# Separate transpose path for the pooled V chunks through DRAM, and a new place in the step schedule for the x/K flips, `load_b` and one of the attention operand sums

A Trainium2 kernel in Tile, reviewed for correctness before it was run.

## The reference

~~~python
import numpy as np
import jax
import jax.numpy as jnp
def _softmax(x, axis=-1):
    return jax.nn.softmax(x, axis=axis)
def _gelu(x):
    return jax.nn.gelu(x, approximate=True)
def _silu(x):
    return jax.nn.silu(x)
def _sigmoid(x):
    return jax.nn.sigmoid(x)
def _layernorm(x, axis=-1, eps=1e-5):
    m = jnp.mean(x, axis=axis, keepdims=True)
    v = jnp.var(x, axis=axis, keepdims=True)
    return (x - m) / jnp.sqrt(v + eps)
def _scatter_add(tgt, idx, src, axis=0):
    return tgt.at[idx].add(src)
def _segment_sum(src, seg, n):
    return jax.ops.segment_sum(src, seg, n)
kernel_name = 'mk_conv_seq_d2_conv_nchw512_ba0c9a'
def setup_inputs(seed: int = 0):
    np.random.seed(seed)
    _w = jnp.asarray
    def _rec_inputs():
        import jax
        import jax.numpy as jnp
        _gk = jax.random.key(seed)
        x = -0.0003929 + 0.9999 * jax.random.normal(jax.random.fold_in(_gk, 1), (8, 512, 64, 64), jnp.float32)
        return x
    x = _rec_inputs()
    def _L0_conv_setup():
        import jax, jax.numpy as jnp
        import numpy as np
        B, C, H, W = (8, 512, 64, 64)
        K = 8
        def conv1x1(x, w, b):
            return jnp.einsum('bchw,oc->bohw', x, w) + b[None, :, None, None]
        def maxpool2x2(x):
            b, c, h, w = x.shape
            return x.reshape(b, c, h // 2, 2, w // 2, 2).max(axis=(3, 5))
        key = jax.random.key(seed)
        ks = jax.random.split(key, 9)
        Cqk, Cv = (C // K, C // 2)
        sc = lambda fan_in: 1.0 / np.sqrt(fan_in)
        return {'x': jax.random.normal(ks[0], (B, C, H, W), jnp.float32), 'Wf': jax.random.normal(ks[1], (Cqk, C), jnp.float32) * sc(C), 'bf': jnp.zeros((Cqk,), jnp.float32), 'Wg': jax.random.normal(ks[2], (Cqk, C), jnp.float32) * sc(C), 'bg': jnp.zeros((Cqk,), jnp.float32), 'Wh': jax.random.normal(ks[3], (Cv, C), jnp.float32) * sc(C), 'bh': jnp.zeros((Cv,), jnp.float32), 'Wv': jax.random.normal(ks[4], (C, Cv), jnp.float32) * sc(Cv), 'bv': jnp.zeros((C,), jnp.float32), 'gamma': jnp.float32(0.5)}
    _L0_conv_all = _L0_conv_setup()
    _L0_conv_in = {k: v for k, v in _L0_conv_all.items() if k in ('Wf', 'bf', 'Wg', 'bg', 'Wh', 'bh', 'Wv', 'bv', 'gamma', )}
    del _L0_conv_all
    def _L1_conv_setup():
        import jax, jax.numpy as jnp
        import numpy as np
        PARAM = 10.0
        EPS = 1e-10
        def delu(x):
            return PARAM * jax.nn.relu(x) + jnp.exp(PARAM * jnp.minimum(x, 0.0))
        key = jax.random.key(seed)
        ks = jax.random.split(key, 8)
        B, C, H, W = (8, 512, 64, 64)
        d = C // 8
        x = jax.random.normal(ks[0], (B, C, H, W), dtype=jnp.float32)
        wq = jax.random.normal(ks[1], (d, C), dtype=jnp.float32) * 0.02
        bq = jnp.zeros((d,), dtype=jnp.float32)
        wk = jax.random.normal(ks[2], (d, C), dtype=jnp.float32) * 0.02
        bk = jnp.zeros((d,), dtype=jnp.float32)
        wv = jax.random.normal(ks[3], (C, C), dtype=jnp.float32) * 0.02
        bv = jnp.zeros((C,), dtype=jnp.float32)
        gamma = jnp.zeros((1,), dtype=jnp.float32) + 0.5
        return {'x': x, 'wq': wq, 'bq': bq, 'wk': wk, 'bk': bk, 'wv': wv, 'bv': bv, 'gamma': gamma}
    _L1_conv_all = _L1_conv_setup()
    _L1_conv_in = {k: v for k, v in _L1_conv_all.items() if k in ('wq', 'bq', 'wk', 'bk', 'wv', 'bv', 'gamma', )}
    del _L1_conv_all
    return {
        "x": x,
        "L0_conv_Wf": _L0_conv_in["Wf"],
        "L0_conv_bf": _L0_conv_in["bf"],
        "L0_conv_Wg": _L0_conv_in["Wg"],
        "L0_conv_bg": _L0_conv_in["bg"],
        "L0_conv_Wh": _L0_conv_in["Wh"],
        "L0_conv_bh": _L0_conv_in["bh"],
        "L0_conv_Wv": _L0_conv_in["Wv"],
        "L0_conv_bv": _L0_conv_in["bv"],
        "L0_conv_gamma": _L0_conv_in["gamma"],
        "L1_conv_wq": _L1_conv_in["wq"],
        "L1_conv_bq": _L1_conv_in["bq"],
        "L1_conv_wk": _L1_conv_in["wk"],
        "L1_conv_bk": _L1_conv_in["bk"],
        "L1_conv_wv": _L1_conv_in["wv"],
        "L1_conv_bv": _L1_conv_in["bv"],
        "L1_conv_gamma": _L1_conv_in["gamma"],
    }
def reference(x, L0_conv_Wf, L0_conv_bf, L0_conv_Wg, L0_conv_bg, L0_conv_Wh, L0_conv_bh, L0_conv_Wv, L0_conv_bv, L0_conv_gamma, L1_conv_wq, L1_conv_bq, L1_conv_wk, L1_conv_bk, L1_conv_wv, L1_conv_bv, L1_conv_gamma):
    import jax
    import jax.numpy as jnp
    def _L0_conv_ref(x, Wf, bf, Wg, bg, Wh, bh, Wv, bv, gamma):
        import jax, jax.numpy as jnp
        import numpy as np
        B, C, H, W = (8, 512, 64, 64)
        K = 8
        def conv1x1(x, w, b):
            return jnp.einsum('bchw,oc->bohw', x, w) + b[None, :, None, None]
        def maxpool2x2(x):
            b, c, h, w = x.shape
            return x.reshape(b, c, h // 2, 2, w // 2, 2).max(axis=(3, 5))
        b, c, h, w = x.shape
        f = conv1x1(x, Wf, bf).reshape(b, c // K, h * w)
        g = maxpool2x2(conv1x1(x, Wg, bg))
        v = maxpool2x2(conv1x1(x, Wh, bh))
        hwp = h // 2 * (w // 2)
        g = g.reshape(b, c // K, hwp)
        v = v.reshape(b, c // 2, hwp)
        s = jnp.einsum('bcn,bcm->bnm', f, g)
        beta = jax.nn.softmax(s, axis=-1)
        o = jnp.einsum('bcm,bnm->bcn', v, beta).reshape(b, c // 2, h, w)
        return gamma * conv1x1(o, Wv, bv) + x
    def _L1_conv_ref(x, wq, bq, wk, bk, wv, bv, gamma):
        import jax, jax.numpy as jnp
        import numpy as np
        PARAM = 10.0
        EPS = 1e-10
        def delu(x):
            return PARAM * jax.nn.relu(x) + jnp.exp(PARAM * jnp.minimum(x, 0.0))
        B, C, H, W = x.shape
        N = H * W
        xf = x.reshape(B, C, N)
        Q = jnp.einsum('dc,bcn->bdn', wq, xf) + bq[None, :, None]
        K = jnp.einsum('dc,bcn->bdn', wk, xf) + bk[None, :, None]
        V = jnp.einsum('ec,bcn->ben', wv, xf) + bv[None, :, None]
        Qf = delu(Q).transpose(0, 2, 1)
        Kf = delu(K)
        KV = jnp.einsum('bmn,bcn->bmc', Kf, V)
        norm = 1.0 / jnp.einsum('bnd,bd->bn', Qf, jnp.sum(Kf, axis=-1) + EPS)
        attn = jnp.einsum('bnd,bdc,bn->bcn', Qf, KV, norm)
        attn = attn.reshape(B, C, H, W)
        return x + gamma[0] * attn
    def _gn(v, G=32, eps=1e-5):
        B_, C_, H_, W_ = v.shape
        g = v.reshape(B_, G, C_ // G, H_, W_)
        m = jnp.mean(g, axis=(2, 3, 4), keepdims=True)
        s = jnp.var(g, axis=(2, 3, 4), keepdims=True)
        return ((g - m) / jnp.sqrt(s + eps)).reshape(v.shape)
    def _ln_c(v, eps=1e-6):
        m = jnp.mean(v, axis=1, keepdims=True)
        s = jnp.var(v, axis=1, keepdims=True)
        return (v - m) / jnp.sqrt(s + eps)
    def _ln_t(v, eps=1e-5):
        m = jnp.mean(v, axis=-1, keepdims=True)
        s = jnp.var(v, axis=-1, keepdims=True)
        return (v - m) / jnp.sqrt(s + eps)
    def _to_tokens(v):
        B_, C_, H_, W_ = v.shape
        return v.reshape(B_, C_, H_ * W_).transpose(0, 2, 1)
    def _from_tokens(t, like):
        B_, C_, H_, W_ = like.shape
        return t.transpose(0, 2, 1).reshape(B_, C_, H_, W_)
    x = _L0_conv_ref(x, L0_conv_Wf, L0_conv_bf, L0_conv_Wg, L0_conv_bg, L0_conv_Wh, L0_conv_bh, L0_conv_Wv, L0_conv_bv, L0_conv_gamma)
    x = _L1_conv_ref(x, L1_conv_wq, L1_conv_bq, L1_conv_wk, L1_conv_bk, L1_conv_wv, L1_conv_bv, L1_conv_gamma)
    return x
~~~

## The kernel before

This version read memory that it had not written, or went out of bounds:

~~~text
RuntimeError: Attempt to read data for sbuf tensor xf_55_16958 (id: 2141) accessed memory that's potentially conflicting with
  - xf_54_16745 (line 445, id: 2117)
~~~

Parts that the change does not touch are left out, as marked.

~~~python
from contextlib import ExitStack
import concourse.bass as bass
import concourse.tile as tile
from concourse import mybir
from concourse._compat import with_exitstack
from concourse.masks import make_identity
F32 = mybir.dt.float32
AF = mybir.ActivationFunctionType
ALU = mybir.AluOpType
AX = mybir.AxisListType
PARAM = 10.0
EPS = 1e-10
P = 128
QP = 32
CH = 512
SAFE = 1e27
@with_exitstack
def tile_two_attention_blocks(
    ctx: ExitStack,
    tc: tile.TileContext,
    x: bass.AP,
    WfT: bass.AP,
# ... lines 23 to 38 left out
):
    nc = tc.nc
    B, C, H, W = x.shape
    N = H * W
    D = WfT.shape[1]
    CV = WhT.shape[1]
    KT = C // P
    VT = CV // P
    NCHUNK = N // CH
    M = N // 4
    MT = M // P
    NT = CH // P
    TOTAL = B * NCHUNK
    HN = CH // 2
# ... lines 53 to 55 left out
    const = ctx.enter_context(tc.tile_pool(name="const", bufs=1))
    w_p = const.tile([P, 20, P], F32, name="w_p")
    b_fg = const.tile([P, 1], F32, name="b_fg")
    b_h = const.tile([P, VT], F32, name="b_h")
    w_v = const.tile([P, VT, C], F32, name="w_v")
    b_v0 = const.tile([P, KT], F32, name="b_v0")
    g0 = const.tile([P, 1], F32, name="g0")
    w_kqk = const.tile([P, KT, 3 * D], F32, name="w_kqk")
    b_kq = const.tile([P, 2], F32, name="b_kq")
    b_v1 = const.tile([P, C], F32, name="b_v1")
    g1 = const.tile([P, 1], F32, name="g1")
    ident = const.tile([P, P], F32, name="ident")
    make_identity(nc, ident)
    two = const.tile([P, D], F32, name="two")
    nc.gpsimd.tensor_tensor(two, ident[:, 0:D], ident[:, D : 2 * D], ALU.add)
    ones = const.tile([P, P], F32, name="ones")
    nc.gpsimd.memset(ones, 1.0)
    kk = const.tile([P, CH], F32, name="kk")
    kb = const.tile([P, P], F32, name="kb")
    nc.gpsimd.memset(kb, 0.0)
    gb_v0 = const.tile([P, KT], F32, name="gb_v0")
    b10_kq = const.tile([P, 2], F32, name="b10_kq")
    def winograd_weights(name, a11, a12, a21, a22, shape):
        t = const.tile([P, 4] + shape, F32, name=name)
# ... lines 80 to 124 left out
    def load_late():
# ... lines 126 to 139 left out
        nc.sync.dma_start(out=b_v1, in_=bv1.rearrange("(o c) -> o c", o=1).to_broadcast([P, C]))
        nc.sync.dma_start(out=g1, in_=gamma1.to_broadcast([P, 1]))
    def prepare_late(i):
        if i == 0:
            nc.gpsimd.tensor_scalar(w_v, w_v, g0, None, ALU.mult)
        elif i < 5:
            form_w_v7(i)
        else:
            nc.vector.tensor_scalar(gb_v0, b_v0, g0, None, ALU.mult)
            nc.vector.tensor_scalar(b10_kq, b_kq, PARAM, None, ALU.mult)
            nc.vector.tensor_scalar(b_v1, b_v1, g1, None, ALU.mult)
    chk = const.tile([P, 2, TOTAL], F32, name="chk")
    def half(e):
        return slice(e * D, (e + 1) * D)
    def run(ctx, general):
        xa = ctx.enter_context(tc.tile_pool(name="xa", bufs=1))
        xb = ctx.enter_context(tc.tile_pool(name="xb", bufs=1))
        yc = ctx.enter_context(tc.tile_pool(name="yc", bufs=2))
        image = ctx.enter_context(tc.tile_pool(name="image", bufs=2))
        qpool = ctx.enter_context(tc.tile_pool(name="qpool", bufs=5))
        work1 = ctx.enter_context(tc.tile_pool(name="work1", bufs=1))
        work = ctx.enter_context(tc.tile_pool(name="work", bufs=2))
        temp = ctx.enter_context(tc.tile_pool(name="temp", bufs=7))
        turned = ctx.enter_context(tc.tile_pool(name="turned", bufs=1))
        small = ctx.enter_context(tc.tile_pool(name="small", bufs=4))
        rows = ctx.enter_context(tc.tile_pool(name="rows", bufs=2, space=bass.MemoryType.DRAM))
        spilled = ctx.enter_context(tc.tile_pool(name="spilled", bufs=12, space=bass.MemoryType.DRAM))
        psum = ctx.enter_context(tc.tile_pool(name="psum", bufs=1, space=bass.MemoryType.PSUM))
        ring = {"next": 0, "of": (0, 8), "steady": False}
        def bank(name, tag=None):
            if tag is None:
                first, n = ring["of"]
                tag = f"m{first + ring['next'] % n}"
                ring["next"] += 1
            return psum.tile([P, CH], F32, tag=tag, name=name)
        def fixed(i, late=None):
            if ring["steady"]:
                return f"m{i}"
            return None if late is None or ring["of"] == (0, 8) else f"m{late}"
        def wide(name, i):
            return bank(name, f"m{4 + i}" if ring["of"] == (0, 4) and i < 4 else None)
        def scratch(name):
            return temp.tile([P, CH], F32, tag="t", name=name)
        if not general:
            w_fg = work1.tile([P, VT, CH], F32, tag="o", name="w_fg").rearrange("p v n -> p (v n)")
# ... lines 185 to 187 left out
            w_h = work1.tile([P, 2, CH], F32, tag="r", name="w_h").rearrange("p i n -> p (i n)")
            w_h = w_h.rearrange("p (k n) -> p k n", k=KT)
            nc.scalar.dma_start(out=w_h, in_=WhT.rearrange("(k p) o -> p k o", p=P))
            nc.scalar.dma_start(out=b_fg[0:D], in_=bf.rearrange("(p o) -> p o", o=1))
            nc.scalar.dma_start(out=b_fg[D : 2 * D], in_=bg.rearrange("(p o) -> p o", o=1))
            nc.scalar.dma_start(out=b_h, in_=bh.rearrange("(k p) -> p k", p=P))
        def blocks(name, tag):
            return work1.tile([P, 4, HN], F32, tag=tag, name=name)
        LEAD = NCHUNK + 1
        V_RUN = CV // NT
        V_AT = CH
        K_AT = CH + V_RUN
        WIDE = K_AT + P
        x_a, x_b = {}, {}
        def load_a(a):
            b, j = divmod(a, NCHUNK)
            if a == LEAD - 2:
                x_a[a] = xb.tile([P, KT, CH], F32, tag="xb", name=f"xa_{a}")
            elif a < LEAD - 2 and a % 3 < 2:
                if a == 0:
                    x_a["early"] = work1.tile([P, 2, KT, CH], F32, tag="E", name="x_early")
                x_a[a] = x_a["early"][:, a % 3]
            else:
                x_a[a] = xa.tile([P, KT, CH], F32, tag="xa", name=f"xa_{a}")
            if a == 0:
                for k in range(KT):
                    nc.sync.dma_start(out=x_a[a][:, k, :], in_=xr[b, :, k, bass.ts(j, CH)])
            else:
                if a == 1 and not general:
                    nc.gpsimd.tensor_copy(x_a[a][0:1, 0, 0:1], w_fg[0:1, 0, 2 * D - 1 : 2 * D])
                nc.sync.dma_start(out=x_a[a], in_=xr[b, :, :, bass.ts(j, CH)])
        def waits(s):
            return TOTAL - NCHUNK <= s < TOTAL - 1
        def load_b(s):
            b, j = divmod(s, NCHUNK)
            if waits(s - 1) and s % 2:
                x_b[s] = xa.tile([P, KT, CH], F32, tag="xa", name=f"xb_{s}")
            else:
                x_b[s] = xb.tile([P, KT, CH], F32, tag="xb", name=f"xb_{s}")
            nc.sync.dma_start(out=x_b[s], in_=xr[b, :, :, bass.ts(j, CH)])
        st = {}
        fs, vps, spills = {}, {}, {}
        th, es, sums, totals, rq, rtots, te, os_, to = ({} for _ in range(9))
        pxs, x_last, stored, late = [], {}, {}, {}
        kTs, xTs, pks, qq, flipped, moved = ({} for _ in range(6))
        def pool(dst, src):
            nc.vector.tensor_reduce(
# ... lines 235 to 238 left out
        def image_of(a):
            b, j = divmod(a, NCHUNK)
            if j == 0 and b not in st:
                st[b] = {
                    "g": image.tile([P, MT // 2, P], F32, tag="g", name=f"g_{b}"),
                    "vT": image.tile([P, MT, CV], F32, tag="vT", name=f"vT_{b}"),
                    "ks": image.tile([P, NCHUNK], F32, tag="ks", name=f"ks_{b}"),
                    "G": image.tile([P, C], F32, tag="G", name=f"G_{b}"),
                }
            return st[b]
        convs, firsts, zeroth = {}, {}, {}
        B_SLOT = {
# ... lines 251 to 253 left out
        B_SUMS = (
# ... lines 255 to 262 left out
        OPERAND = {
# ... lines 264 to 267 left out
        CHAIN = {
# ... lines 269 to 274 left out
        HEADS = {1: 4, 3: 5, 8: 6, 14: 7, 11: 7}
        def parity(t, r):
            return t.rearrange("p (y r w) -> p r y w", r=2, w=W)[:, r]
        def a_conv(a):
# ... lines 279 to 284 left out
            def operand(name):
                if name not in v:
                    if name[0] == "b":
                        v[name] = parity(x_a[a][:, int(name[1]), :], int(name[2]))
                    else:
# ... lines 290 to 294 left out
                        elif t not in slots:
                            slots[t] = work1.tile([P, 2, HN], F32, tag=f"B{t}", name=f"v{t}_{a}")
                        v[name] = rows_of(slots[t][:, i, :])
                return v[name]
            s_early = a < LEAD - 1
            def sums(first, last):
                for i, (to_, x, y, op) in enumerate(B_SUMS[first:last]):
                    e = nc.vector if s_early and first == 0 else nc.gpsimd
# ... lines 303 to 316 left out
            def first_20():
                tag = "o" if s_early and a % 2 else "h"
                acc["h"] = work1.tile([P, 2, VT, HN], F32, tag=tag, name=f"h_{a}")
# ... lines 320 to 349 left out
            def out_pool():
                vp = vps[a] = work1.tile([P, VT, P], F32, tag="vp", name=f"vp_{a}")
# ... lines 352 to 398 left out
        def a_direct(a):
            b, j = divmod(a, NCHUNK)
            todo, m = [], []
            def product(k):
# ... lines 403 to 407 left out
            def evict():
                f = spills[a] = scratch(f"fs_{a}")
                nc.scalar.activation(f, m[0], AF.Identity, bias=b_fg)
                h = m_sb["h"] = scratch(f"h0_{a}").rearrange("p (v n) -> p v n", v=VT)
                for v in range(VT):
                    nc.scalar.activation(
                        parity_rows(h[:, v]), parity(m[1 + v], 0), AF.Identity, bias=b_h[:, v : v + 1]
                    )
            m_sb = {}
            def parity_rows(t):
                return t.rearrange("p (y w) -> p y w", w=W)
            def out():
                h, f = m_sb["h"], spills[a]
                for v in range(VT):
                    nc.vector.scalar_tensor_tensor(
                        parity_rows(h[:, v]), parity(m[1 + v], 1), b_h[:, v : v + 1],
                        parity_rows(h[:, v]), ALU.add, ALU.max,
                    )
                vp = vps[a] = work1.tile([P, VT, P], F32, tag="vp", name=f"vp_{a}")
# ... lines 427 to 436 left out
                )
            for k in range(KT):
                todo.append((17.9 + 0.1 * k, product, (k,)))
            todo.append((20.0, evict, ()))
            todo.append((21.0, out, ()))
            convs[a] = todo
        def flips(of):
            if of not in flipped:
                flipped[of] = work1.tile([P, NT, WIDE], F32, tag="xf", name=f"xf_{of}")
            return flipped[of]
        def move(of, s, a, k=True):
            u = flipped.pop(of)
            x = moved[of] = turned.tile([P, NT, WIDE], F32, tag="xT", name=f"xT_{of}")
            for q in range(NT):
                first = 0 if s is not None else CH
                last = WIDE if k and s is not None and q // 2 == s % 2 else V_AT + V_RUN if a is not None else CH
                for r in range(NT):
                    nc.sync.dma_start(
                        out=x[bass.ts(r, QP), q, first:last], in_=u[bass.ts(q, QP), r, first:last]
                    )
            if s is not None:
                xTs[s] = x[:, :, 0:CH].rearrange("p q (t k i) -> p t k q i", t=NT, k=KT)
        def store_f(a):
            d = fs[a] = spilled.tile([D, CH], F32, tag="f", name=f"fd_{a}")
            nc.sync.dma_start(out=d, in_=spills.pop(a)[0:D])
        def load_f(n):
            f = work1.tile([P, CH], F32, tag="f", name=f"f_{n}")
            for e in range(2):
                nc.sync.dma_start(out=f[half(e)], in_=fs[n])
            fs[n] = f
        def flip_v(a, of):
            nc.vector.transpose(
                flips(of)[:, :, V_AT:K_AT].rearrange("p q (v i) -> p v q i", v=VT),
                vps[a].rearrange("p v (q i) -> p v q i", q=NT),
            )
        def join_v(a, of):
            b, j = divmod(a, NCHUNK)
            v = st[b]["vT"][:, j, :].rearrange("p (q n) -> p q n", q=NT)
            nc.scalar.copy(v, moved[of][:, :, V_AT:K_AT])
        def a_turn(a):
            b, j = divmod(a, NCHUNK)
            vT = bank(f"pvT_{a}", "m2")
            for v in range(VT):
                nc.tensor.transpose(vT[:, bass.ts(v, P)], vps[a][:, v, :], ident)
            nc.scalar.copy(
                st[b]["vT"][:, j, :].rearrange("p (q v i) -> p v q i", q=NT, v=VT),
                vT[:, 0:CV].rearrange("p (v q i) -> p v q i", v=VT, q=NT),
            )
        def sums_of_v(b):
            hm = MT // 2
            a11, a12, a21, a22 = (
                st[b]["vT"][:, bass.ts(j, hm), bass.ts(i, P)] for i in range(2) for j in range(2)
            )
            s1, s2, s3, s4 = (
                work1.tile([P, hm, P], F32, tag=f"S{i}", name=f"S{i}_{b}") for i in range(1, 5)
# ... lines 492 to 496 left out
            nc.gpsimd.tensor_tensor(s3, a11, a21, ALU.subtract)
            st[b]["v7"] = {1: a11, 2: a12, 3: s4, 4: a22, 5: s1, 6: s2, 7: s3}
        def exponentials():
            if "E" not in late:
                late["E"] = work1.tile([P, MT, CH], F32, tag="E", name="E")
            return late["E"]
        def weigh(s, i):
            g = st[s // NCHUNK]["g"]
            sc = [wide(f"s_{s}_{i}_{e}", 2 * i + e) for e in range(2)]
            for e in range(2):
                nc.tensor.matmul(sc[e], g[half(e), i, :], fs[s][half(e), :], start=True, stop=True)
            if i == 0:
                es[s] = exponentials()
            for e in range(2):
                nc.scalar.activation(es[s][:, 2 * i + e, :], sc[e], AF.Exp)
        def weigh_general(s, t):
            g = st[s // NCHUNK]["g"]
            sc = [bank(f"s_{s}_{t}_{e}") for e in range(2)]
            for e in range(2):
                nc.tensor.matmul(
                    sc[e], fs[s][half(e), bass.ts(t, P)], g[half(e), :, :], start=True, stop=True
                )
            nmaxs = []
            for e in range(2):
                nmaxs.append(small.tile([P, 1], F32, tag="nmax", name=f"nmax_{s}_{t}_{e}"))
                nc.vector.tensor_reduce(nmaxs[e], sc[e], AX.X, ALU.max, negate=True)
            nc.vector.tensor_tensor(nmaxs[0], nmaxs[0], nmaxs[1], ALU.min)
            if t == 0:
# ... lines 525 to 536 left out
        def sum_of_e(s, m):
            if m == 2:
                r = sums[s] = work1.tile([P, 2, CH], F32, tag="r", name=f"r_{s}")
# ... lines 540 to 558 left out
        def invert(s):
            if by_quarters(s):
                rq[s] = work1.tile([P, P], F32, tag="rq", name=f"rq_{s}")
# ... lines 562 to 564 left out
        def spread_inverses(s):
            d = rows.tile([NT, P], F32, tag="rd", name=f"rd_{s}")
            nc.sync.dma_start(out=d, in_=rq[s][0:P:QP, :])
            u = rtots[s] = work1.tile([P, CH], F32, tag="rb", name=f"rb_{s}")
# ... lines 569 to 582 left out
        def normalize_block(s, i, j):
            b = block(s, i, j)
            r = rtots[s][:, bass.ts(j, HN)].unsqueeze(1).to_broadcast([P, MT // 2, HN])
            nc.vector.tensor_tensor(b, b, r, ALU.mult)
        def sums_of_e(s, i):
            if i == 1:
                te[s] = {1: block(s, 0, 0), 2: block(s, 1, 0), 3: block(s, 1, 1)}
# ... lines 590 to 600 left out
        def attend(s, at, ts):
# ... lines 602 to 617 left out
            def out_2():
                o = os_[s] = work1.tile([P, VT, CH], F32, tag="o", name=f"o_{s}")
# ... lines 620 to 640 left out
        def project(s, at, t, t_store):
# ... lines 642 to 675 left out
            def store():
                b, j = divmod(s, NCHUNK)
                nc.sync.dma_start(out=outr[b, :, :, bass.ts(j, CH)], in_=x_b[s])
            last = s + LEAD >= TOTAL
            for i, n, n_last in ((1, 0, 0), (2, 1, 1), (4, 2, 2), (6, 4.4, 3), (7, 5.4, 4), (5, 7.4, 6), (3, 9.4, 9)):
                at(t + 0.86 * (n_last if last else n), product, i)
            t_evict, t_add = ((3.45, 6.05), (5.6, 6.3, 8.2, 8.6)) if last else ((4.6, 7.2), (6.2, 6.7, 8.5, 8.9))
            at(t + 0.9, evict, (0, 0))
            at(t + t_evict[0], evict, (1, 0))
# ... lines 685 to 706 left out
        def features_sum(s):
            b, j = divmod(s, NCHUNK)
            ex, r = pks[s]
            if j % 2 == 0:
                qq[s // 2] = qpool.tile([P, CH], F32, tag="qq", name=f"qq_{s // 2}")
            nc.vector.scalar_tensor_tensor(
                kk, ex, 1.0, r, ALU.min, ALU.add, accum_out=st[b]["ks"][:, j : j + 1]
            )
        def copy_q(s):
            q = half(1 - s % 2)
            nc.scalar.copy(qq[s // 2][q, :], kk[q, :])
        def flip_k(s):
            k = half(s % 2)
            nc.vector.transpose(
                flips(s)[k, :, K_AT:WIDE].rearrange("p q (t i) -> p t q i", t=NT),
                kk[k].rearrange("p (t q i) -> p t q i", t=NT, q=NT),
            )
        def join_k(s):
            kT = kTs[s] = work.tile([P, NT, D], F32, tag="kT", name=f"kT_{s}")
            u = moved[s][:, bass.ts(s % 2, 2), K_AT:WIDE]
            nc.scalar.copy(
                kT.rearrange("p t (h i) -> p h t i", h=2), u.rearrange("p h (t i) -> p h t i", t=NT)
            )
        def flip_x(s, k):
            nc.vector.transpose(
                flips(s)[:, :, 0:CH].rearrange("p q (t k i) -> p k t q i", t=NT, k=KT)[:, k],
                x_b[s][:, k, :].rearrange("p (t q i) -> p t q i", t=NT, q=NT),
            )
# ... lines 735 to 739 left out
        def copy_x(s):
            xT = turned.tile([P, NT, WIDE], F32, tag="xT", name=f"xT_{s}")[:, :, 0:CH]
            xTs[s] = xT.rearrange("p q (t k i) -> p t k q i", t=NT, k=KT)
            for t in range(NT):
                src = pxs[t].rearrange("p (k q i) -> p k q i", k=KT, q=NT)
                if t < NT // 2:
                    nc.vector.tensor_copy(xTs[s][:, t], src)
                else:
                    nc.scalar.copy(xTs[s][:, t], src)
        def turn_k(s):
            pt = bank(f"pkT_{s}").rearrange("p (t n) -> p t n", n=P)
            for t in range(NT):
                nc.tensor.transpose(pt[:, t, :], kk[:, bass.ts(t, P)], ident)
            kTs[s] = work.tile([P, NT, D], F32, tag="kT", name=f"kT_{s}")
            nc.scalar.copy(kTs[s], pt[:, :, half(s % 2)])
        def gather(s, at, t, t_out):
            b, j = divmod(s, NCHUNK)
            G, m = st[b]["G"], {}
            def product():
                pg = m["pg"] = bank(f"pg_{s}", fixed(0))
                for t in range(NT):
                    nc.tensor.matmul(
                        pg[half(t % 2), :], kTs[s][:, t, :], xTs[s][:, t],
                        start=(t < 2), stop=(t >= NT - 2),
                    )
# ... lines 765 to 771 left out
        def load_wv1(b):
            if b < B - 1:
                w = yc.tile([P, KT, C], F32, tag="y", name=f"w_v1_{b}")
            else:
                w = image.tile([P, KT, C], F32, tag="vT", name=f"w_v1_{b}")
            st[b]["w_v1"] = w
            nc.sync.dma_start(out=w, in_=wv1r)
        def start_kb(b):
            s = st[b]
            kp = small.tile([P, 1], F32, tag="kp", name=f"kp_{b}")
            ks = s["ks"].rearrange("p (j e) -> p e j", e=2)
            for e in range(2):
                nc.vector.tensor_reduce(kp[half(e)], ks[half(e), e, :], AX.X, ALU.add)
            kx = small.tile([P, 1], F32, tag="kx", name=f"kx_{b}")
            nc.vector.tensor_copy(kx[0:D], kp[D : 2 * D])
            nc.vector.tensor_copy(kx[D : 2 * D], kp[0:D])
            ksum = s["ksum"] = image.tile([P, 1], F32, tag="ksum", name=f"ksum_{b}")
# ... lines 789 to 793 left out
        def turn_G_now(b, at, t):
            s = st[b]
            def product():
# ... lines 797 to 801 left out
                gT = s["gT"] = work1.tile([P, KT, D], F32, tag="gT", name=f"gT_{b}")
                nc.scalar.mul(gT, pt, g1)
            at(t, product)
        def turn_G(b, at, ts):
            s = st[b]
            m = {}
            def flip():
# ... lines 809 to 812 left out
                )
            def move():
                m["g2"] = scratch(f"g2_{b}").rearrange("p (q n) -> p q n", q=NT)
                for q in range(NT):
                    for r in range(NT):
                        nc.sync.dma_start(out=m["g2"][bass.ts(r, QP), q], in_=m["u"][bass.ts(q, QP), r])
            def out():
                gT = s["gT"] = work1.tile([P, KT, D], F32, tag="gT", name=f"gT_{b}")
# ... lines 821 to 826 left out
        def make_KV(b, at, t, t_out, t_copy):
# ... lines 828 to 837 left out
            def out():
                kv = s["kv"] = work1.tile([P, C], F32, tag="kv", name=f"kv_{b}")
# ... lines 840 to 845 left out
                nc.vector.tensor_copy(kv[half(0), hc:C], kv[half(1), hc:C])
            def copy():
                kv = s["kv"]
                nc.scalar.copy(kv[half(1), 0:hc], kv[half(0), 0:hc])
# ... lines 850 to 852 left out
        def normalize(pair, at, t, t_invert, t_out):
# ... lines 854 to 861 left out
            def inversion():
                rd = scratch(f"rq_pd_{pair}")[:, 0:P]
                nc.vector.reciprocal(rd, m["pd"])
                d = rows.tile([2 * NT, P], F32, tag="rn", name=f"rn_{pair}_row")
# ... lines 866 to 879 left out
        def finish(pair, ks, at, t, t_out):
            b, jp = divmod(pair, NCHUNK // 2)
            m = {}
            def product():
                kv = st[b]["kv"]
                y = m["y"] = yc.tile([P, 2, 2, CH], F32, tag="y", name=f"y_{pair}_{ks[0]}")
# ... lines 886 to 911 left out
        def place_first(s):
            place(s, *(
                work1.tile([P, 2, HN], F32, tag=f"B{k}", name=f"x1_{s}_{k}").rearrange(
# ... lines 915 to 917 left out
        def place_whole(s, tag):
            place(s, work1.tile([P, NT, WIDE], F32, tag=tag, name=f"x1_{s}")[:, :, 0:CH])
        def place_rest(s):
            place(s, *(
                work1.tile([P, 2, HN], F32, tag=f"B{4 + k}", name=f"x1_{s}_{k}").rearrange(
                    "p (o i) n -> p o (i n)", o=1
                ) for k in range(2)
            ), work1.tile([P, 2, VT, HN], F32, tag="h", name=f"x1_{s}_2").rearrange("p k v n -> p k (v n)"))
        def place_half(s, *tags):
            place(s, *(work1.tile([P, 2, CH], F32, tag=t, name=f"x1_{s}_{t}") for t in tags))
        def place_two(s):
            e = work1.tile([P, MT, CH], F32, tag="E", name=f"x1_{s}")
            place(s, e[:, 0:KT, :])
            place(s + 1, e[:, KT:MT, :])
        def divisors(pair):
            if "d" not in late:
                late["d"] = bank("d").rearrange("p (i t e) -> p i t e", t=NT, e=2)[:, 0 : NCHUNK // 2]
            for t in range(NT):
                nc.tensor.matmul(
                    late["d"][:, pair % (NCHUNK // 2), t, :], qq[pair][:, bass.ts(t, P)],
                    kb[:, 0:P:D], start=True, stop=True,
                )
        def invert_divisors(n):
            if n == 0:
                late["rd"] = small.tile([P, NCHUNK // 2, NT, 2], F32, tag="rd", name="rd")
            i = slice(2 * n, 2 * n + 2)
            nc.vector.reciprocal(late["rd"][:, i], late["d"][:, i])
        def spread(pair):
            u = scratch(f"u_{pair}")
            r = late["rd"][:, pair % (NCHUNK // 2)].rearrange("p t e -> p (t e)")
            nc.scalar.copy(
                u.rearrange("p (i d) -> p i d", d=D), r.unsqueeze(2).to_broadcast([P, 2 * NT, D])
            )
# ... lines 951 to 955 left out
        def finish_last(pair, k):
            b, jp = divmod(pair, NCHUNK // 2)
            for e in range(2):
                pa = bank(f"pa_{pair}_{k}_{e}")
                hf = half(1 - e)
                nc.tensor.matmul(
                    pa, st[b]["kv"][hf, bass.ts(k, P)], qq[pair][hf, :], start=True, stop=True
                )
                x = x_last[2 * pair + e][k]
                if k < KT - 1:
                    nc.vector.tensor_tensor(x, x, pa, ALU.add)
                else:
                    y = scratch(f"y_{pair}_{e}")
                    nc.scalar.copy(y, pa)
                    nc.gpsimd.tensor_tensor(x, x, y, ALU.add)
        def store_last(pair, h):
            for s in (2 * pair, 2 * pair + 1):
                b, j = divmod(s, NCHUNK)
                for t, k, n in stored[s]:
                    if n == KT:
                        t, k, n = t[:, bass.ts(h, KT // 2), :], h * KT // 2, KT // 2
                    if k // (KT // 2) == h:
                        nc.sync.dma_start(out=outr[b, :, k : k + n, bass.ts(j, CH)], in_=t)
        def step(s):
            here, after = 0 <= s < TOTAL, 0 <= s + 1 < TOTAL
            a = s + LEAD
            b, j = divmod(s, NCHUNK)
            b_c = b - 1
            c_here = 0 <= b_c < B
            pair = (b_c * NCHUNK + j) // 2
            work = []
            ring["of"] = (0, 4) if s < 0 else (3, 5) if here else (0, 8)
            ring["steady"] = here and a < TOTAL
            def at(t, fn, *args):
                work.append((t, len(work), fn, args))
            if here and s <= TOTAL - NCHUNK:
                at(8.21 if a <= TOTAL else 0.5, load_b, s)
            if TOTAL - NCHUNK <= s < TOTAL - 1:
                at(24.9, load_b, s + 1)
            if 0 <= a and a + 2 < LEAD:
                at(0.0, load_a, a + 2)
            if LEAD <= a + 1 < TOTAL:
                at(32.15, load_a, a + 1)
            if c_here and here and j == 0:
                at(0.6, load_wv1, b_c)
            if here:
                ts = {
                    1: (0.0, None), 2: (1.7, 4.0), 3: (3.45, None), 6: (8.8, 10.7), 7: (10.5, 12.4),
                    4: (12.2, 14.1), 5: (15.8, 17.7),
                } if a <= TOTAL else {
                    1: (0.0, None), 2: (1.7, 4.0), 3: (3.9, None), 6: (14.4, 16.1), 7: (16.2, 17.9),
                    4: (17.9, 19.7), 5: (19.6, 22.5),
                }
                if s == 0:
                    ts.update({6: (4.0, 4.5), 7: (4.1, 4.6), 4: (4.2, 4.7), 5: (4.3, 4.8)})
                attend(s, at, ts)
                at(-0.15 if a <= TOTAL and s else -0.6, sums_of_e, s, 3)
                at(5.6 if a <= TOTAL and s else 0.3, sums_of_e, s, 4)
                if a <= TOTAL and s:
                    at(-0.1, sums_of_e, s, 2)
            if 0 <= s - 1 < TOTAL:
                late_k = waits(s - 1)
                if late_k:
# ... lines 1019 to 1021 left out
                    at(26.25, copy_q, s - 1)
                elif here:
                    at(11.95 if a <= TOTAL else 0.1, copy_q, s - 1)
                else:
                    at(-0.5, features_exp, s - 1)
                    at(-0.4, features_sum, s - 1)
                    at(-0.39, copy_q, s - 1)
                if late_k:
                    at(29.3, turn_k, s - 1)
                elif here and a <= TOTAL:
                    at(-0.13, flip_k, s - 1)
                    for k in range(KT):
                        at(5.61 + 0.01 * k, flip_x, s - 1, k)
                    at(8.2, move, s - 1, s - 1, a - 1)
                    at(12.0, join_k, s - 1)
                elif here:
                    at(3.6, join_k, s - 1)
                if here:
                    gather(s - 1, at, *((30.9, 32.6) if late_k else (13.9, 16.0) if a <= TOTAL else (12.6, 13.5)))
            if c_here and here and j == 0:
                at(5.7 if a < TOTAL else 0.2, start_kb, b_c)
                if a < TOTAL:
# ... lines 1044 to 1048 left out
            if s == TOTAL - NCHUNK:
                at(8.0, late["out"])
            if c_here and here and j == 1 and a <= TOTAL:
                make_KV(b_c, at, 5.5, 5.55, 6.0)
            if c_here and here and j == 0:
                normalize(pair, at, 14.2 if a < TOTAL else 12.65, 15.95 if a < TOTAL else 13.7, 35.9 if a < TOTAL else 38.6)
            if c_here and here and j % 2 == 1 and j < NCHUNK - 1:
                normalize(pair + 1, at, 14.2 if a <= TOTAL else 12.65, 15.95 if a < TOTAL else 22.6 if a <= TOTAL else 13.7, 35.9 if a < TOTAL else 38.6)
            if c_here and here and j % 2 == 1:
                cover = a == TOTAL
                t = 21.4 if cover else 9.2 if a > TOTAL else 8.0 if j == 1 else 3.6
                finish(pair, (0, 1), at, t, 24.9 if cover else 22.6 if a >= TOTAL else 8.15 if j == 1 else 3.75)
                finish(pair, (2, 3), at, 32.4 if cover else t + 0.1, None if cover else 22.7 if a >= TOTAL else 8.206)
            if 0 <= a < TOTAL:
                if a + 2 < LEAD - 1:
                    a_conv(a + 2)
                    at(30.7, *zeroth[a + 2][1:2], *zeroth[a + 2][2])
                if a >= LEAD - 1:
                    a_conv(a)
                for t, fn, args in firsts.pop(a + 1, []) + convs.pop(a):
                    at(t, fn, *args)
                if here:
                    at(37.65, store_f, a)
                if 0 < a <= LEAD:
# ... lines 1073 to 1077 left out
            if 0 <= a - 1 < TOTAL:
                early = a == NCHUNK
                if early:
                    at(29.2, a_turn, a - 1)
                else:
                    if ("pool", a - 1) in late:
                        at(6.9, late["pool", a - 1])
                    of = s - 1 if s > 0 else f"v{a}"
                    at(8.0 if s > 0 else 18.5, flip_v, a - 1, of)
                    if s <= 0:
                        at(18.7, move, of, None, a - 1)
                    at(13.0 if s > 0 else 28.2, join_v, a - 1, of)
                if a % NCHUNK == 0:
                    at(29.25 if early else 31.3, sums_of_v, (a - 1) // NCHUNK)
            if s == -2:
                at(34.3, weigh_two, 0, 0)
                at(34.4, weigh_two, 0, 2)
            if s == -1:
                for m in (2, 4, 6, 8):
                    at(17.0, sum_of_e, 0, m)
            if after:
                n = s + 1
                if here:
                    at(5.7, weigh_two, n, 0)
                    at(7.5, weigh_two, n, 2)
                    for m, t in ((2, 9.3), (4, 10.6), (6, 11.8), (8, 13.1)):
                        at(t, sum_of_e, n, m)
                if not here:
                    t, t_invert = 23.3, 23.31
                elif s == 0:
# ... lines 1108 to 1120 left out
                elif by_quarters(n):
                    at(t_invert + 0.01, spread_inverses, n)
                if not general:
                    at(19.0 if t_invert == 15.9 and a < TOTAL else 26.0 if t_invert > 22 else 21.5, look, n)
                ts = {0: (28.3, 28.29, 33.5, 33.52), 1: (29.35, 29.4, 31.7, 31.8)}
                for i, t in zip((1, 0, 3, 2), ts.get(n, (36.6, 24.72, 32.3, 27.0) if a < TOTAL and c_here and j % 2 else (36.6, 24.0, 32.3, 25.2) if a < TOTAL else (24.3, 26.0, 27.3, 29.2))):
                    at(t, normalize_block, n, i // 2, i % 2)
                at(36.7 if a < TOTAL and n else 33.6, sums_of_e, n, 1)
                if not (a < TOTAL and n):
                    at(36.0, sums_of_e, n, 2)
            if here:
                project(s, at, *((20.9, 31.15) if a < TOTAL else (24.8, 37.6)))
                if not waits(s):
                    at(33.0 if a < TOTAL else 35.0, features, s)
                    if s < TOTAL - 1:
                        at(36.6 if a < TOTAL else 37.2, features_exp, s)
                        at(36.65 if a < TOTAL else 37.3, features_sum, s)
                        if a > TOTAL - 1:
                            at(37.4, flip_k, s)
                            at(37.5, move, s, s, None)
                if s < TOTAL - 1:
                    if a >= TOTAL:
                        for k in range(KT):
                            at(36.1 + 0.01 * k, flip_x, s, k)
                        if waits(s):
                            at(36.2, move, s, s, None, False)
                else:
                    at(40.4, turn_x, s)
            if not general and s == -LEAD:
                at(0.1, load_late)
            if not general and -7 <= s < -1:
                at(8.22, prepare_late, s + 7)
            first = TOTAL - NCHUNK
            if s == TOTAL - 4:
                at(30.0, load_wv1, B - 1)
            if s == TOTAL - 2:
                at(37.3, place_first, first)
            if s == TOTAL - 1:
                at(0.7, place_whole, first + 1, "xf")
                at(5.0, place_rest, first + 2)
                at(22.0, place_half, first + 3, "T1", "T3")
                at(22.1, place_two, first + 5)
                at(36.9, place_half, first + 4, "T2", "T4")
            if s == TOTAL:
                pairs = [first // 2 + i for i in range(NCHUNK // 2)]
                x_last[s - 1] = [x_b[s - 1][:, k, :] for k in range(KT)]
                stored[s - 1] = [(x_b[s - 1], 0, KT)]
# ... lines 1168 to 1193 left out
        if not general:
            busy = bank("busy")[:, 0:P]
            for _ in range(18):
                nc.tensor.matmul(busy, ones, ones, start=True, stop=True)
            weights = product_weights(w_fg, w_h, work1.tile([P, 2, P * 4], F32, tag="T1", name="spare").rearrange("p i n -> p (i n)").rearrange("p (i n) -> p i n", n=P))
        load_a(0)
        load_a(1)
        for a in range(2):
            if not general:
                next(weights)
                a_direct(a)
# ... lines 1205 to 1212 left out
    ENGINES = {
# ... lines 1214 to 1218 left out
    least = const.tile([P, 1], F32, name="least")
    good = const.tile([P, 2 * TOTAL], F32, name="good")
    nc.vector.tensor_scalar(good, chk.rearrange("p c s -> p (c s)"), SAFE, None, ALU.is_lt)
    nc.vector.tensor_reduce(least, good, AX.X, ALU.min)
    with tc.tile_pool(name="row", bufs=1, space=bass.MemoryType.PSUM) as last:
        row = last.tile([1, P], F32, name="row")
        nc.tensor.transpose(row, least, ident)
        nc.vector.tensor_reduce(least[0:1], row, AX.X, ALU.min)
    bad = const.tile([1, 1], mybir.dt.int32, name="bad")
# ... lines 1228 to 1232 left out
_TURNED = ["L0_conv_Wf", "L0_conv_Wg", "L0_conv_Wh", "L0_conv_Wv", "L1_conv_wq", "L1_conv_wk", "L1_conv_wv"]
_INS = [
# ... lines 1235 to 1238 left out
_OUT = ((8, 512, 64, 64), "float32")
def kernel(**inputs):
# ... lines 1241 to 1245 left out
    for name in _INS:
# ... lines 1247 to 1253 left out
        args.append(
            nc.dram_tensor(f"in_{name}_dram", a.shape, mybir.dt.from_np(a.dtype), kind="ExternalInput").ap()
        )
    dt = mybir.dt.from_np(_np.dtype(_OUT[1]))
    args.append(nc.dram_tensor("out_0_dram", _OUT[0], dt, kind="ExternalOutput").ap())
# ... lines 1259 to 1263 left out
~~~

## The change

The shared `xf`/`xT` tiles held x, V and K columns together, so a move could cover V columns that had no writer in that step. The change gives V its own small tile `vf` and a DRAM bounce `vd`: `flip_v`, `move_v` and `join_v` place the transposed chunk straight into `vT`. The x and K flips and their move now run at the end of their own step, so `load_b` can start at the beginning of the next one. One operand sum, `sums_of_e(s, 3)`, moves later into the room that opens.

~~~diff
--- before.py
+++ after.py
@@ -193,12 +193,9 @@
             nc.scalar.dma_start(out=b_h, in_=bh.rearrange("(k p) -> p k", p=P))
         def blocks(name, tag):
             return work1.tile([P, 4, HN], F32, tag=tag, name=name)
         LEAD = NCHUNK + 1
-        V_RUN = CV // NT
-        V_AT = CH
-        K_AT = CH + V_RUN
-        WIDE = K_AT + P
+        WIDE = CH + P
         x_a, x_b = {}, {}
         def load_a(a):
             b, j = divmod(a, NCHUNK)
             if a == LEAD - 2:
@@ -439,41 +436,46 @@
                 todo.append((17.9 + 0.1 * k, product, (k,)))
             todo.append((20.0, evict, ()))
             todo.append((21.0, out, ()))
             convs[a] = todo
-        def flips(of):
-            if of not in flipped:
-                flipped[of] = work1.tile([P, NT, WIDE], F32, tag="xf", name=f"xf_{of}")
-            return flipped[of]
-        def move(of, s, a, k=True):
-            u = flipped.pop(of)
-            x = moved[of] = turned.tile([P, NT, WIDE], F32, tag="xT", name=f"xT_{of}")
+        def flips(s):
+            if s not in flipped:
+                flipped[s] = work1.tile([P, NT, WIDE], F32, tag="xf", name=f"xf_{s}")
+            return flipped[s]
+        def move(s, k=True):
+            u = flipped.pop(s)
+            x = moved[s] = turned.tile([P, NT, WIDE], F32, tag="xT", name=f"xT_{s}")
             for q in range(NT):
-                first = 0 if s is not None else CH
-                last = WIDE if k and s is not None and q // 2 == s % 2 else V_AT + V_RUN if a is not None else CH
+                n = WIDE if k and q // 2 == s % 2 else CH
                 for r in range(NT):
-                    nc.sync.dma_start(
-                        out=x[bass.ts(r, QP), q, first:last], in_=u[bass.ts(q, QP), r, first:last]
-                    )
-            if s is not None:
-                xTs[s] = x[:, :, 0:CH].rearrange("p q (t k i) -> p t k q i", t=NT, k=KT)
+                    nc.sync.dma_start(out=x[bass.ts(r, QP), q, 0:n], in_=u[bass.ts(q, QP), r, 0:n])
+            xTs[s] = x[:, :, 0:CH].rearrange("p q (t k i) -> p t k q i", t=NT, k=KT)
         def store_f(a):
             d = fs[a] = spilled.tile([D, CH], F32, tag="f", name=f"fd_{a}")
             nc.sync.dma_start(out=d, in_=spills.pop(a)[0:D])
         def load_f(n):
             f = work1.tile([P, CH], F32, tag="f", name=f"f_{n}")
             for e in range(2):
                 nc.sync.dma_start(out=f[half(e)], in_=fs[n])
             fs[n] = f
-        def flip_v(a, of):
+        def flip_v(a):
+            u = flipped["v", a] = work1.tile([P, NT, CV // NT], F32, tag="vf", name=f"vf_{a}")
             nc.vector.transpose(
-                flips(of)[:, :, V_AT:K_AT].rearrange("p q (v i) -> p v q i", v=VT),
-                vps[a].rearrange("p v (q i) -> p v q i", q=NT),
+                u.rearrange("p q (v i) -> p v q i", v=VT), vps[a].rearrange("p v (q i) -> p v q i", q=NT)
             )
-        def join_v(a, of):
+        def move_v(a):
             b, j = divmod(a, NCHUNK)
-            v = st[b]["vT"][:, j, :].rearrange("p (q n) -> p q n", q=NT)
-            nc.scalar.copy(v, moved[of][:, :, V_AT:K_AT])
+            d = rows.tile([NT, P, CV // NT], F32, tag="vd", name=f"vd_{a}")
+            nc.sync.dma_start(out=d.rearrange("r p n -> p r n"), in_=flipped.pop(("v", a)))
+            moved["v", a] = d
+        def join_v(a):
+            b, j = divmod(a, NCHUNK)
+            d = moved.pop(("v", a))
+            for r in range(NT):
+                nc.sync.dma_start(
+                    out=st[b]["vT"][bass.ts(r, QP), j, :].rearrange("p (q n) -> p q n", q=NT),
+                    in_=d[r].rearrange("(q p) n -> p q n", q=NT),
+                )
         def a_turn(a):
             b, j = divmod(a, NCHUNK)
             vT = bank(f"pvT_{a}", "m2")
             for v in range(VT):
@@ -717,14 +719,14 @@
             nc.scalar.copy(qq[s // 2][q, :], kk[q, :])
         def flip_k(s):
             k = half(s % 2)
             nc.vector.transpose(
-                flips(s)[k, :, K_AT:WIDE].rearrange("p q (t i) -> p t q i", t=NT),
+                flips(s)[k, :, CH:WIDE].rearrange("p q (t i) -> p t q i", t=NT),
                 kk[k].rearrange("p (t q i) -> p t q i", t=NT, q=NT),
             )
         def join_k(s):
             kT = kTs[s] = work.tile([P, NT, D], F32, tag="kT", name=f"kT_{s}")
-            u = moved[s][:, bass.ts(s % 2, 2), K_AT:WIDE]
+            u = moved[s][:, bass.ts(s % 2, 2), CH:WIDE]
             nc.scalar.copy(
                 kT.rearrange("p t (h i) -> p h t i", h=2), u.rearrange("p h (t i) -> p h t i", t=NT)
             )
         def flip_x(s, k):
@@ -988,9 +990,9 @@
             ring["steady"] = here and a < TOTAL
             def at(t, fn, *args):
                 work.append((t, len(work), fn, args))
             if here and s <= TOTAL - NCHUNK:
-                at(8.21 if a <= TOTAL else 0.5, load_b, s)
+                at(0.0 if a <= TOTAL else 0.5, load_b, s)
             if TOTAL - NCHUNK <= s < TOTAL - 1:
                 at(24.9, load_b, s + 1)
             if 0 <= a and a + 2 < LEAD:
                 at(0.0, load_a, a + 2)
@@ -1008,9 +1010,9 @@
                 }
                 if s == 0:
                     ts.update({6: (4.0, 4.5), 7: (4.1, 4.6), 4: (4.2, 4.7), 5: (4.3, 4.8)})
                 attend(s, at, ts)
-                at(-0.15 if a <= TOTAL and s else -0.6, sums_of_e, s, 3)
+                at(7.05 if a <= TOTAL and s else -0.6, sums_of_e, s, 3)
                 at(5.6 if a <= TOTAL and s else 0.3, sums_of_e, s, 4)
                 if a <= TOTAL and s:
                     at(-0.1, sums_of_e, s, 2)
             if 0 <= s - 1 < TOTAL:
@@ -1028,12 +1030,8 @@
                     at(-0.39, copy_q, s - 1)
                 if late_k:
                     at(29.3, turn_k, s - 1)
                 elif here and a <= TOTAL:
-                    at(-0.13, flip_k, s - 1)
-                    for k in range(KT):
-                        at(5.61 + 0.01 * k, flip_x, s - 1, k)
-                    at(8.2, move, s - 1, s - 1, a - 1)
                     at(12.0, join_k, s - 1)
                 elif here:
                     at(3.6, join_k, s - 1)
                 if here:
@@ -1081,13 +1079,11 @@
                     at(29.2, a_turn, a - 1)
                 else:
                     if ("pool", a - 1) in late:
                         at(6.9, late["pool", a - 1])
-                    of = s - 1 if s > 0 else f"v{a}"
-                    at(8.0 if s > 0 else 18.5, flip_v, a - 1, of)
-                    if s <= 0:
-                        at(18.7, move, of, None, a - 1)
-                    at(13.0 if s > 0 else 28.2, join_v, a - 1, of)
+                    at(6.95 if here else 18.5, flip_v, a - 1)
+                    at(7.0 if here else 18.7, move_v, a - 1)
+                    at(12.0 if here else 20.0, join_v, a - 1)
                 if a % NCHUNK == 0:
                     at(29.25 if early else 31.3, sums_of_v, (a - 1) // NCHUNK)
             if s == -2:
                 at(34.3, weigh_two, 0, 0)
@@ -1134,17 +1130,16 @@
                     at(33.0 if a < TOTAL else 35.0, features, s)
                     if s < TOTAL - 1:
                         at(36.6 if a < TOTAL else 37.2, features_exp, s)
                         at(36.65 if a < TOTAL else 37.3, features_sum, s)
-                        if a > TOTAL - 1:
-                            at(37.4, flip_k, s)
-                            at(37.5, move, s, s, None)
+                        at(36.66 if a < TOTAL else 37.4, flip_k, s)
+                        at(36.67 if a < TOTAL else 37.5, move, s)
                 if s < TOTAL - 1:
+                    for k in range(KT):
+                        at((36.61 if a < TOTAL else 36.1) + 0.01 * k, flip_x, s, k)
                     if a >= TOTAL:
-                        for k in range(KT):
-                            at(36.1 + 0.01 * k, flip_x, s, k)
                         if waits(s):
-                            at(36.2, move, s, s, None, False)
+                            at(36.2, move, s, False)
                 else:
                     at(40.4, turn_x, s)
             if not general and s == -LEAD:
                 at(0.1, load_late)
~~~

## The check

The check is the build for the chip, then a run in the instruction-level simulator with its race detector on. The run must end, and the outputs must be finite and agree with the reference within bounds. The ways it can end:

A. it passes
B. a data race: two accesses to the same memory (SBUF, PSUM or DRAM) that nothing orders, a PSUM bank conflict among them
C. a semaphore race: a wait that different increments can meet, or an increment or clear that is not ordered with a wait and can change what the wait sees
D. deadlock or hang: instructions wait on each other for ever, whether the build finds the cycle, the simulator stops, or the run times out
E. NaN or inf turns up in an output or on the way
F. wrong values: finite, but they differ from the reference by more than the check allows
G. a read of memory that was never written or still holds another tile's data, or an access out of bounds
H. the build refuses the kernel: no space, an operand or instruction that the hardware rules do not allow, or a check of the builder such as low-precision accumulation
I. the chip stops the program with an error

## The review, before the run

Sizes: TOTAL=64, NCHUNK=8, LEAD=9, NT=4, VT=2, D=64, CV=256, MT=8, HN=256.

**Earlier fault.** `xf_55` was moved over V columns that nobody had written. Now `n = WIDE if k and q // 2 == s % 2 else CH`. `flip_x` writes 0:CH on all partitions, and `flip_k` writes CH:WIDE on `half(s % 2)`, which is exactly blocks q with q//2 == s%2. With `move(s, False)` only 0:CH is read. `join_k` reads only the two q that were moved. Safe.

**V layout.** The 32×32 block transpose gives u[32q+i', r, 32v+i] = V[128v+32q+i, pixel 32r+i']. `move_v` stores d[r,p,n]=u[p,r,n]. `join_v` puts d[r, 32q+p, n] at vT[32r+p, j, 64q+n]. This is the (q v i) order that `a_turn` writes. Safe.

**V timing.** The deferred pool is at 6.9, `flip_v` at 6.95, `move_v` at 7.0, `join_v` at 12.0, `sums_of_v` at 31.3. In early steps the order is 18.5, 18.7, 20.0. The `vd` reads follow its one write through a tracked tile. Safe.

**Slots and space.** `xf` and `xT` each lose 1 KiB per partition and `vf` adds 1 KiB, so space shrinks. `xT_s` is written at 36.67, after `gather(s-1)` at 13.9. The last visible read of `x_b[s-1]` in the steady state is `flip_x` in step s-1, before `load_b(s)` at 0.0. `kk` is rewritten at 36.65, after `copy_q` at 11.95. No slot cycle found. At s=55 the order is 36.1, 37.2, 37.3, 37.4, 37.5. Safe.

**`sums_of_e(s, 3)`, from -0.15 to 7.05: least trust.** `exponentials()` returns one tile for the whole run, so `es[s]` and `es[s+1]` share bytes. In the same step `at(5.7, weigh_two, n, 0)` should run `weigh` for i=0 and 1. Those write `es[s][:, 2 * i + e, :]`, rows 0..3 of E, for chunk s+1. Rows 4..7 follow at 7.5.

The body of `sums_of_e` is not shown, but the rest pins it down. `v7` with s3 = a11 − a21, and `te[s] = {1: block(0,0), 2: block(1,0), 3: block(1,1)}`, are the Winograd form. Its sums are T1=B12−B11, T2=B22−T1, T3=B22−B12, T4=T2−B21. The old order ran 3 before 2, so sum 3 cannot use T2. The new order runs 4 before 3, so sum 3 cannot be the T2 that T4 needs. Sum 3 is therefore T3, and it reads B12 = E[:, 0:4, HN:].

At 7.05 those bytes already hold raw exponentials of chunk s+1. Tile orders accesses by emission, so this is a legal read of initialised data: no race and no slot error. Product 7, at 10.5, uses the wrong operand in steps 1..55. Step 0 and steps 56..63 keep -0.6 and are right.

**Size of the error.** Scores are f·g over 64 channels. The mean term has deviation about 8.2 and the rest about 5.6, so an image's largest raw score is about 45 and exp reaches 1e19 to 1e20. With x1 ≈ 0.35·e^max, K ≈ 0.16·e^max and the factor 10 of delu, `gather`'s products are a few times e^(2·max). They overflow fp32 near max = 43.7.

G then becomes inf, the `w_v1` product mixes infinities of both signs, and NaN reaches the output. `features_exp` probably also yields inf, which `ALU.min` clamps. The SAFE check would not help if, as its name and time suggest, `look` examines the exponential sums, which stay right. If the overflow is rarer than estimated, the result is finite and far off.

**What would clear it:** a hidden body whose sum 3 reads only rows 4..7.

Chances: A 13%, B 3%, C 1%, D 3%, E 48%, F 26%, G 3%, H 2%, I 1%.

Forecast: E.

## The result

The version produced NaN or inf.

~~~text
NonfiniteError: dt.float32@pk_1_1405_set:[[512, 128], [1, 512]]_acted has 30766 nonfinite elements, 46.9451904296875%
~~~

## The repair

A later version passed the same check. Against the failing version:

~~~diff
--- before.py
+++ after.py
@@ -581,20 +581,21 @@
             nc.scalar.activation(pt, pt, AF.Copy, accum_out=chk[:, 0, s : s + 1])
             nc.scalar.activation(pt, rq[s], AF.Copy, accum_out=chk[:, 1, s : s + 1])
         def block(s, i, j):
             return es[s][:, bass.ts(i, MT // 2), bass.ts(j, HN)]
         def normalize_block(s, i, j):
             b = block(s, i, j)
             r = rtots[s][:, bass.ts(j, HN)].unsqueeze(1).to_broadcast([P, MT // 2, HN])
             nc.vector.tensor_tensor(b, b, r, ALU.mult)
         def sums_of_e(s, i):
+            if s not in te:
+                te[s] = {1: block(s, 0, 0), 2: block(s, 1, 0), 3: block(s, 1, 1)}
             if i == 1:
-                te[s] = {1: block(s, 0, 0), 2: block(s, 1, 0), 3: block(s, 1, 1)}
                 te[s][5] = blocks(f"T1_{s}", "T1")
                 nc.vector.tensor_tensor(te[s][5], block(s, 0, 1), block(s, 0, 0), ALU.subtract)
             elif i == 2:
                 te[s][6] = blocks(f"T2_{s}", "T2")
                 nc.vector.tensor_tensor(te[s][6], block(s, 1, 1), te[s][5], ALU.subtract)
             elif i == 3:
                 te[s][7] = blocks(f"T3_{s}", "T3")
                 nc.vector.tensor_tensor(te[s][7], block(s, 1, 1), block(s, 0, 1), ALU.subtract)
             else:
@@ -1005,19 +1006,20 @@
                     1: (0.0, None), 2: (1.7, 4.0), 3: (3.45, None), 6: (8.8, 10.7), 7: (10.5, 12.4),
                     4: (12.2, 14.1), 5: (15.8, 17.7),
                 } if a <= TOTAL else {
                     1: (0.0, None), 2: (1.7, 4.0), 3: (3.9, None), 6: (14.4, 16.1), 7: (16.2, 17.9),
                     4: (17.9, 19.7), 5: (19.6, 22.5),
                 }
                 if s == 0:
                     ts.update({6: (4.0, 4.5), 7: (4.1, 4.6), 4: (4.2, 4.7), 5: (4.3, 4.8)})
                 attend(s, at, ts)
-                at(7.05 if a <= TOTAL and s else -0.6, sums_of_e, s, 3)
+                if not (a <= TOTAL and s):
+                    at(-0.6, sums_of_e, s, 3)
                 at(5.6 if a <= TOTAL and s else 0.3, sums_of_e, s, 4)
                 if a <= TOTAL and s:
                     at(-0.1, sums_of_e, s, 2)
             if 0 <= s - 1 < TOTAL:
                 late_k = waits(s - 1)
                 if late_k:
                     at(21.3, features, s - 1)
                     at(24.75, features_exp, s - 1)
                     at(26.2, features_sum, s - 1)
@@ -1076,19 +1078,19 @@
             if 0 <= a - 1 < TOTAL:
                 early = a == NCHUNK
                 if early:
                     at(29.2, a_turn, a - 1)
                 else:
                     if ("pool", a - 1) in late:
                         at(6.9, late["pool", a - 1])
                     at(6.95 if here else 18.5, flip_v, a - 1)
                     at(7.0 if here else 18.7, move_v, a - 1)
-                    at(12.0 if here else 20.0, join_v, a - 1)
+                    at(22.0 if here else 20.0, join_v, a - 1)
                 if a % NCHUNK == 0:
                     at(29.25 if early else 31.3, sums_of_v, (a - 1) // NCHUNK)
             if s == -2:
                 at(34.3, weigh_two, 0, 0)
                 at(34.4, weigh_two, 0, 2)
             if s == -1:
                 for m in (2, 4, 6, 8):
                     at(17.0, sum_of_e, 0, m)
             if after:
@@ -1116,18 +1118,20 @@
                     at(26.3, spread_now, n)
                 elif by_quarters(n):
                     at(t_invert + 0.01, spread_inverses, n)
                 if not general:
                     at(19.0 if t_invert == 15.9 and a < TOTAL else 26.0 if t_invert > 22 else 21.5, look, n)
                 ts = {0: (28.3, 28.29, 33.5, 33.52), 1: (29.35, 29.4, 31.7, 31.8)}
                 for i, t in zip((1, 0, 3, 2), ts.get(n, (36.6, 24.72, 32.3, 27.0) if a < TOTAL and c_here and j % 2 else (36.6, 24.0, 32.3, 25.2) if a < TOTAL else (24.3, 26.0, 27.3, 29.2))):
                     at(t, normalize_block, n, i // 2, i % 2)
                 at(36.7 if a < TOTAL and n else 33.6, sums_of_e, n, 1)
+                if a < TOTAL and n:
+                    at(36.605, sums_of_e, n, 3)
                 if not (a < TOTAL and n):
                     at(36.0, sums_of_e, n, 2)
             if here:
                 project(s, at, *((20.9, 31.15) if a < TOTAL else (24.8, 37.6)))
                 if not waits(s):
                     at(33.0 if a < TOTAL else 35.0, features, s)
                     if s < TOTAL - 1:
                         at(36.6 if a < TOTAL else 37.2, features_exp, s)
                         at(36.65 if a < TOTAL else 37.3, features_sum, s)
~~~

## Which parts matter

Each of these was run through the same check:

- only the part of the repair at lines 590 to 591 (from `if i == 1:`) of the failing version: produced NaN or inf, as before
- only the part of the repair at lines 1085 to 1085 (from `at(12.0 if here else 20.0, join_v, a - 1)`) of the failing version: produced NaN or inf, as before
- the repair without its part at lines 1014 to 1014 (from `at(7.05 if a <= TOTAL and s else -0.6, sums_of_e, s, 3)`) of the failing version: produced NaN or inf, as before
- the repair without its part at lines 1085 to 1085 (from `at(12.0 if here else 20.0, join_v, a - 1)`) of the failing version: passed the check

## Why

**The fault.** `exponentials()` makes one tile, `late["E"] = work1.tile([P, MT, CH], F32, tag="E", name="E")`, and returns it for every chunk. `es[s]` and `es[s + 1]` are therefore the same bytes. In step s, `at(5.7, weigh_two, n, 0)` with n = s + 1 begins to fill them for the next chunk. By its arguments and by `es[s][:, 2 * i + e, :]` it writes rows 0 to 3. Rows 4 to 7 follow with `at(7.5, weigh_two, n, 2)`.

The change moved `sums_of_e(s, 3)` from -0.15 to 7.05. The repair's context shows what that sum is: `block(s, 1, 1)` minus `block(s, 0, 1)`. The second operand is `es[s][:, 0:4, 256:512]`. At 7.05 it holds exp(score) of chunk s + 1, not yet divided, because the `normalize_block` calls for that chunk come at 24.0 or later in this part of the run. The first operand still holds chunk s. T3 becomes a normalized block minus a raw one, and product 7, listed at 10.5, uses it.

**Why this message.** The condition `a <= TOTAL and s` spares step 0, so step 1 is the first bad one, and the error names `pk_1_1405`. If that number is the chunk, the stop comes at the first chunk with a wrong T3.

The count 30766 out of 128 × 512 = 65536 is 46.9 percent. That fits an exponential of ten times the K/Q product: fp32 overflows once the argument passes about 88.7, that is K above about 8.9. Correct values have a spread of some tenths. If the raw exponentials swell them enough, nearly every positive entry overflows, and about half are positive. The body of `features` is left out, so the exact instruction is inferred.

No race or stale-read error comes first. It is one tile, its bytes are initialized, and Tile orders the accesses as emitted.

**What removes it.** The call at 7.05 is dropped for `a <= TOTAL and s`, and `at(36.605, sums_of_e, n, 3)` is added under `a < TOTAL and n`. Step n has its a one higher, so the two conditions cover the same chunks. At 36.605 of the step before, blocks (0, 1) and (1, 1) of chunk n are normalized: at 36.6 and 32.3, or earlier for n = 1. The next `weigh_two` into E comes a step later. This is a cure, since the outputs then agree with the reference.

The repair without its change at line 1014 still fails: T3 is made correctly at 36.605 and made again wrongly at 7.05. The lines at 590 to 591 do not cure it alone, which a run shows. They are needed because sum 3 now precedes sum 1 at 36.7, and `te[s]` must already exist; the repair without them was not run. The added 36.605 call was not run alone or left out either; without it `te[s][7]` would have no maker for those chunks.

The `join_v` change from 12.0 to 22.0 has nothing to do with the fault. Alone it fails as before, and the repair without it passes.

**Not settled.** The evidence does not show whether the elements are inf or NaN. It does not show what later stages would have produced.

## On a chip

By the code, yes: the emitted order makes the chip form the same wrong T3 for chunks 1 to 55, so the attention output is wrong there whether or not anything overflows. The message shown reports the nonfinite values of one tensor, where the run stopped. No run on a chip is shown.

## The review in hindsight

The review named the line, the cause and the letter. The deciding step was to see that "`exponentials()` returns one tile for the whole run" and to set 5.7 against 7.05. It also deduced sum 3 correctly from the operand list and from the old and new order of the sums, and it bounded the bad steps as 1 to 55.

One real flaw lies in the path to the nonfinite value. The review led with `gather`: "They overflow fp32 near max = 43.7". It set that beside an estimated largest score of about 45, a close call that left F at 26 percent. The exponential of the features got one clause: "`features_exp` probably also yields inf, which `ALU.min` clamps".

The tool stopped at a `pk` tensor, most likely just there. The clamp in `features_sum` runs after the activation has produced its result, and the check counts inf on the way. With `PARAM = 10.0`, K above about 8.9 is enough. That bar is far lower than 43.7 in the score's exponent, and it would have justified more weight on E.

## What to carry to other kernels

When a call moves to a later time in a schedule, list every write to the bytes it reads between the old time and the new one, writes made for the next trip included. Under Tile, one tile created once and reused each trip may raise no slot error or race when it is read too late: here the read was ordered and initialized, and the values were wrong. To judge whether wrong data ends as inf, look for the first exponential after it; a later clamp does not keep a check of intermediate results from reporting the inf.
